# A change to a kernel

A Trainium2 kernel in Tile. Each change is traced through the code before it is run; then its result is given, and at the end why.

## The inputs

The reference program's inputs, by name, type and shape:

~~~text
x: float32 [2, 1024, 256]
cond_2048: float32 [2, 512]
cond_1024: float32 [2, 256]
mask_BxS_ik0: int32 [2, 1024]
mask_BxS_ff1: float32 [2, 1024]
L0_cond_ln_g: float32 [256]
L0_cond_ln_b: float32 [256]
L0_cond_ada_w: float32 [768, 512]
L0_cond_ada_b: float32 [768]
L0_cond_in_proj_w: float32 [1024, 256]
L0_cond_conv_w: float32 [512, 4]
L0_cond_conv_b: float32 [512]
L0_cond_x_proj_w: float32 [96, 512]
L0_cond_dt_proj_w: float32 [512, 64]
L0_cond_dt_proj_b: float32 [512]
L0_cond_A_log: float32 [512, 16]
L0_cond_D_param: float32 [512]
L0_cond_out_proj_w: float32 [256, 512]
L1_cond_norm1_g: float32 [256]
L1_cond_norm1_b: float32 [256]
L1_cond_norm2_g: float32 [256]
L1_cond_norm2_b: float32 [256]
L1_cond_Wx: float32 [512, 256]
L1_cond_bx: float32 [512]
L1_cond_Wz: float32 [512, 256]
L1_cond_bz: float32 [512]
L1_cond_Wf: float32 [256, 512]
L1_cond_bf: float32 [256]
L1_cond_Wada: float32 [768, 512]
L1_cond_bada: float32 [768]
L1_cond_Wc1: float32 [512, 512]
L1_cond_bc1: float32 [512]
L1_cond_Wc2: float32 [512, 512]
L1_cond_bc2: float32 [512]
L1_cond_Wdbc1: float32 [96, 512]
L1_cond_Wdt1: float32 [512, 64]
L1_cond_bdt1: float32 [512]
L1_cond_Alog1: float32 [512, 16]
L1_cond_Dp1: float32 [512]
L1_cond_Wdbc2: float32 [96, 512]
L1_cond_Wdt2: float32 [512, 64]
L1_cond_bdt2: float32 [512]
L1_cond_Alog2: float32 [512, 16]
L1_cond_Dp2: float32 [512]
L2_cond_norm_scale: float32 [256]
L2_cond_norm_bias: float32 [256]
L2_cond_Wq: float32 [256, 256]
L2_cond_bq: float32 [256]
L2_cond_Wk: float32 [256, 256]
L2_cond_bk: float32 [256]
L2_cond_Wv: float32 [256, 256]
L2_cond_bv: float32 [256]
L2_cond_film_emb_W: float32 [512, 512]
L2_cond_film_emb_b: float32 [512]
L2_cond_film_norm_scale: float32 [256]
L2_cond_film_norm_bias: float32 [256]
L2_cond_film_out_W: float32 [256, 256]
L2_cond_film_out_b: float32 [256]
L3_cond_norm_w: float32 [256]
L3_cond_norm_b: float32 [256]
L3_cond_q_w: float32 [256, 256]
L3_cond_q_b: float32 [256]
L3_cond_k_w: float32 [256, 256]
L3_cond_k_b: float32 [256]
L3_cond_v_w: float32 [256, 256]
L3_cond_v_b: float32 [256]
L3_cond_emb_w: float32 [512, 512]
L3_cond_emb_b: float32 [512]
L3_cond_sb_norm_w: float32 [256]
L3_cond_sb_norm_b: float32 [256]
L3_cond_out_w: float32 [256, 256]
L3_cond_out_b: float32 [256]
~~~

## The kernel

This version passes the check below. Parts that the changes do not touch are left out, as marked.

~~~python
from contextlib import ExitStack
import concourse.bass as bass
import concourse.tile as tile
from concourse import mybir
from concourse._compat import with_exitstack
from concourse.bass import ts
from concourse.bass_utils import run_bass_kernel_spmd
from concourse.masks import make_identity
F32 = mybir.dt.float32
I32 = mybir.dt.int32
AF = mybir.ActivationFunctionType
ALU = mybir.AluOpType
AX = mybir.AxisListType
B, T, D, DI, N, R = 2, 1024, 256, 512, 16, 64
H, DH = 16, 16
P = 128
NT = T // P
NS, DS = 4, 32
# ... lines 19 to 25 stand in the diff
for _name, _n in (
    ("ln_g0", 2), ("ln_b0", 2), ("ada_b0", 4), ("conv_w", 16), ("conv_b", 4),
    ("dt_b0", 4), ("D0", 4), ("Alog0", 64),
    ("n2g", 2), ("n2b", 2), ("bx", 4), ("bz", 4), ("bc1", 4), ("bc2", 4),
    ("dt_b1", 4), ("dt_b2", 4), ("D1", 4), ("D2", 4), ("Alog1", 64), ("Alog2", 64),
    ("ng2", 2), ("nb2", 2), ("bk2", 2), ("bv2", 2), ("emb_b2", 4), ("fg2", 2), ("fb2", 2),
    ("ng3", 2), ("nb3", 2), ("bq3", 4), ("bk3", 4), ("emb_b3", 4), ("fg3", 2), ("fb3", 2),
# ... lines 33 to 36 left out
_ROWS = {n: i for i, n in enumerate(("bf1", "bq2", "bo2", "bv3", "bo3"))}
@with_exitstack
def kernel_body(ctx: ExitStack, tc: tile.TileContext, a: dict, out: bass.AP):
    nc = tc.nc
    const = ctx.enter_context(tc.tile_pool(name="const", bufs=1))
    wp = ctx.enter_context(tc.tile_pool(name="wp", bufs=1))
    act = ctx.enter_context(tc.tile_pool(name="act", bufs=15))
    hbp = ctx.enter_context(tc.tile_pool(name="hbp", bufs=8))
    small = ctx.enter_context(tc.tile_pool(name="small", bufs=2))
    dram = ctx.enter_context(tc.tile_pool(name="dram", bufs=1, space=bass.MemoryType.DRAM))
    home = [act]
    def abuf(shape=(P, T), dtype=F32, pool=None):
        return (pool or home[0]).tile(list(shape), dtype, tag="act", name="act_t")
    psum = []
    def wide():
        return psum[-1].tile([P, T], F32, tag="dA", name="dA_t", bufs=2)
    def bank(tag=None):
        tag = tag or mode["bank"]
        return psum[-1].tile([P, 512], F32, tag=tag, name=f"{tag}_t", bufs=banks[tag])
    banks = {"bank": 2, "ys": 2, "av": 1, "sc": 6}
    mode = {"bank": "bank", "part": False, "least": 640}
    def hb():
        return hbp.tile([P, T], F32, tag="hb", name="hb_t")
    def dbuf(shape, name):
        return dram.tile(list(shape), F32, tag=name, name=name)
    work = [0]
    def mm(o, w, x, **kw):
        work[0] += x.shape[-1]
        nc.tensor.matmul(o, w, x, **kw)
# ... lines 66 to 71 stand in the diff
    nc.sync.dma_start(cT, a["condT"])
    mcol_i = const.tile([P, B * NT], I32, tag="mcol_i", name="mcol_i")
    nc.sync.dma_start(mcol_i, a["mask_i_cols"])
    ident = const.tile([P, P], F32, tag="ident", name="ident")
    make_identity(nc, ident)
# ... lines 77 to 84 left out
    blk3 = blk.rearrange("p (j i) -> p j i", i=DH)
    nc.gpsimd.affine_select(
        out=blk3, in_=blk3, compare_op=ALU.is_ge, fill=0.0, base=0,
        pattern=[[-DH, 8], [0, DH]], channel_multiplier=1,
# ... lines 89 to 94 left out
    nc.vector.tensor_reduce(fold, ident.rearrange("p (c n) -> p c n", n=NS), AX.X, ALU.add)
    keep = const.tile([P, B * NT], F32, tag="keep", name="keep")
    nc.vector.tensor_scalar(keep, mcol_i, 1.0, None, ALU.not_equal)
    def col(name, i=0, n=1):
        at, size = _COLS[name]
        assert i + n <= size
        return cols[:, at + i : at + i + n]
    def row(name):
        t = small.tile([P, D], F32, tag="row", name="row", bufs=1)
        nc.sync.dma_start(t, a["rows"][0, ts(_ROWS[name], D)].partition_broadcast(P))
        return t
    negA = []
    for i in range(3):
        t = const.tile([P, 64], F32, tag=f"negA{i}", name=f"negA{i}")
        nc.scalar.activation(t, col(f"Alog{i}", 0, 64), AF.Exp)
        nc.vector.tensor_scalar_mul(t, t, -1.0)
# ... lines 111 to 116 stand in the diff
        tiles = []
        for k in range(4):
            t = abuf((P, width))
            nc.sync.dma_start(t, a[name][ts(k, P), :width])
            tiles.append(t)
        return tiles
    def cond_cols(w, bias, n, aff):
        o = const.tile([P, n, B], F32, tag=f"cc_{bias}", name=f"cc_{bias}")
        ps = bank()
        for c in range(n):
            for k in range(4):
                mm(
                    ps[:, c * B : (c + 1) * B], w[k][:, ts(c, P)], sc[:, k, :],
# ... lines 130 to 132 left out
        nc.vector.tensor_tensor(
            o, ps[:, : n * B].rearrange("p (c b) -> p c b", b=B),
# ... lines 135 to 139 left out
        ps = bank()
# ... lines 141 to 162 left out
    cond = {"gate1": [], "s1": [], "o1": []}
    def cond_first():
        w = load_k("ada_w0", 2 * D)
        for _ in cond_cols(w, "ada_b0", 4, (2, 0, "ln_g0", "ln_b0", "aff0")):
# ... lines 167 to 181 left out
    def cond_later():
# ... lines 183 to 190 left out
        for b in range(B):
# ... lines 192 to 194 left out
            yield from cond_rows(w, scb, brow, 2 * D, b, f"gate1_{b}", cond["gate1"])
            o, s = made
            t = small_t((P, 2, D), "t2", 1)[:, 0, :]
            nc.gpsimd.tensor_scalar(s, s, 1.0, None, ALU.add)
            nc.gpsimd.tensor_tensor(t, s, g1[:, 1, :], ALU.mult)
            nc.gpsimd.tensor_tensor(o, o, t, ALU.add)
            nc.gpsimd.tensor_tensor(s, s, g1[:, 0, :], ALU.mult)
            cond["s1"].append(s)
            cond["o1"].append(o)
            yield
    def cond_last():
        for i in (2, 3):
            w = load_k(f"emb_w{i}", 2 * D)
            yield 4 * T
            yield from cond_cols(
# ... lines 210 to 227 stand in the diff
    def pipe(*pairs):
        last = None
        for make, use in pairs:
            if last is not None:
                last[0](last[1])
                if mode["part"]:
                    yield
            last = (use, make())
            yield
        last[0](last[1])
        yield
    def stats(src, mv):
        for j in range(4):
            st = small_t((P, 6), "st", 4)
            nc.vector.bn_stats(st, src[:, j, :])
            nc.vector.bn_aggr(mv[:, j, :], st)
    def root(mv):
        r = small_t((P, mv.shape[1]), "rstd", 4)
        nc.scalar.activation(r, mv[:, :, 1], AF.Ln, bias=eps)
        nc.scalar.activation(r, r, AF.Exp, scale=-0.5)
# ... lines 248 to 256 left out
    def scaled(src, r, q):
        o = abuf((P, 4, D))
        for j in range(4):
            nc.scalar.activation(
                o[:, j, :], src[:, j, :], AF.Identity,
                bias=q[:, j : j + 1], scale=r[:, j : j + 1],
# ... lines 263 to 276 left out
    def silu(t):
        nc.scalar.activation(t, t, AF.Silu)
        nc.scalar.preload_act_table_set("natural_log_exp_and_others")
    def channels(src, dst, func, scale, bias, halves=(0, 1)):
        def turn(i, c):
            ps = bank()
            for j in range(4):
                flip(ps[:, ts(j, P)], src[halves.index(i)][:, j, ts(c, P)])
            return ps
        def take(i, c, ps):
            nc.scalar.activation(
                dst[c][:, ts(i, 512)], ps, AF.Identity, bias=bias(c), scale=scale(c)
            )
        yield from pipe(*(
            (lambda i=i, c=c: turn(i, c), lambda ps, i=i, c=c: take(i, c, ps))
            for i in halves for c in range(2)
        ))
        if func is AF.Silu:
            done = slice(512 * halves[0], 512 * halves[-1] + 512)
# ... lines 296 to 303 stand in the diff
                ps, w[k // 2][:, k % 2, ts(m, P)], src[k][:, ts(ch, 512)],
                start=(k == 0), stop=(k == n - 1),
            )
        return ps
    def projected(w, src, func, bias, res, keep=True, to=None, count=None):
        def take(m, ch, ps):
            if ch == 0:
                res.append(abuf())
            kw = {} if bias is None else {"bias": bias(m)}
            nc.scalar.activation(res[-1][:, ts(ch, 512)], ps, AF.Identity, **kw)
        def leave(m):
# ... lines 315 to 325 stand in the diff
            take(m, 0, ps)
            ps = project(w, src, m, 1)
            yield
            take(m, 1, ps)
            if m < 3:
                ps = project(w, src, m + 1, 0)
            if func is AF.Silu:
# ... lines 333 to 335 left out
    def by_position(w, src, t2, bias=None):
        ps = bank().rearrange("p (t d) -> p t d", t=2)
        n = len(src)
        for i in range(2):
            for k in range(n):
                mm(
                    ps[:, i, :], src[k][:, ts(2 * t2 + i, P)], w[:, k, :],
                    start=(k == 0), stop=(bias is None and k == n - 1),
                )
            if bias is not None:
                mm(ps[:, i, :], ones, bias[0:1, :], start=False, stop=True)
        return ps
    def twice(v, n=2):
        return v.unsqueeze(1).to_broadcast([P, n, D])
    def diag(v, name=None, out=None):
        t = small_t((P, P), name) if out is None else out
        nc.scalar.activation(t, ident, AF.Identity, scale=v)
        return t
    def ssm_inputs(key, u, w_xp, w_dt, dt_b, st):
        dbl = abuf((R + 2 * N, T))
        def low(ch):
            ps = bank()
            for k in range(4):
                mm(
                    ps[: R + 2 * N, :], w_xp[:, k, :], u[k][:, ts(ch, 512)],
                    start=(k == 0), stop=(k == 3),
                )
# ... lines 363 to 373 stand in the diff
            mm(ps, w_dt[:, ts(d, P)], dbl[:R, ts(ch, 512)], start=True, stop=True)
            return ps
        def parts(d, ch, ps, dt, dtu):
            nc.scalar.activation(dt[:, ts(ch, 512)], ps, AF.Abs, bias=col(dt_b, d))
            nc.scalar.activation(dtu[:, ts(ch, 512)], ps, AF.Relu, bias=col(dt_b, d))
        ps = high(0, 0)
        yield
        for d in range(4):
            dt, dtu = abuf(), abuf()
            parts(d, 0, ps, dt, dtu)
            ps = high(d, 1)
            yield
            parts(d, 1, ps, dt, dtu)
            yield
            nc.scalar.activation(dt, dt, AF.Exp, scale=-1.0)
            nc.scalar.activation(dt, dt, AF.Ln, bias=one)
            if d < 3:
# ... lines 391 to 410 stand in the diff
            o, xn, AF.Identity, lambda c: s0[:, c, b : b + 1], lambda c: o0[:, c, b : b + 1]
        )
        w_xp, w_dt = weight("xp_w0", 4, R + 2 * N), weight64("dt_w0")
# ... lines 414 to 420 stand in the diff
            def conv(ch):
                ps = bank()
                for j in range(4):
                    lag = j if ch == 0 else 0
                    mm(
# ... lines 426 to 429 left out
            def shifted(ch, ps):
                nc.scalar.activation(t[:, ts(ch, 512)], ps, AF.Identity, bias=col("conv_b", m))
            yield from pipe(
                (lambda: project(w_in[:1], xn, m, 0), lambda ps: nc.scalar.copy(xin[:, :512], ps)),
                (lambda: project(w_in[:1], xn, m, 1), lambda ps: nc.scalar.copy(xin[:, 512:], ps)),
                (lambda: conv(0), lambda ps: shifted(0, ps)),
# ... lines 436 to 442 stand in the diff
            w_in[1:], xn, AF.Silu, None, [], False, st["g"], st["gates"]
        )
    def layer1(b, x0, st1, st2):
        mz = []
        xn = []
# ... lines 448 to 454 stand in the diff
                wz, mz, AF.Identity, lambda m: col(f"bc{i}", m), z, True, st["u"]
            )
            yield from ssm_inputs(f"{i}{b}", z, w_xp, w_dt, f"dt_b{i}", st)
# ... lines 458 to 469 stand in the diff
                nc.vector.tensor_tensor(v, v, twice(cond["s1"][b], 4), ALU.mult)
                nc.gpsimd.tensor_tensor(v, v, twice(cond["o1"][b], 4), ALU.add)
                yield
            o = []
            yield from normed(skip, o)
# ... lines 475 to 481 stand in the diff
                o, xn, AF.Identity, lambda c: col("n2g", c), lambda c: col("n2b", c)
            )
            yield from projected(
                w_z, xn, AF.Identity, lambda m: col("bz", m), mz
            )
            wz1 = way(1)
            st2["g"] = dbuf((DI, T), f"g1{b}")
            yield from projected(
                w_x, xn, AF.Silu, lambda m: col("bx", m), [], False, st2["g"], st2["gates"]
            )
            wz2.append(way(2))
            yield from one_way(1, st1, wz1)
        def second():
# ... lines 495 to 516 stand in the diff
    class Behind:
        def __init__(self):
            self.queue = []
            self.soon = []
            self.credit = 0
        def add(self, *steps):
            self.queue.extend(steps)
        def first(self, steps, slots):
            self.soon.append([slots, steps])
        def step(self):
            while self.queue:
                at = work[0]
                try:
                    least = next(self.queue[0])
                    return max(work[0] - at, least or mode["least"])
                except StopIteration:
# ... lines 533 to 538 stand in the diff
                    self.soon.remove(v)
                    self.queue.insert(0, v[1])
            self.credit = min(self.credit + columns, 2 * T)
            while self.queue and self.credit > 0:
# ... lines 543 to 548 stand in the diff
                self.step()
    behind = Behind()
    class Scan:
        def __init__(self, key, nA, Dp, rev, gate, add=None):
            self.st = {"key": key, "have": [], "gates": []}
            self.nA, self.Dp, self.rev, self.gate, self.add = nA, Dp, rev, gate, add
            self.bc = [[None] * NK, [None] * NK]
            self.sp, self.ys, self.rest = {}, {}, {}
        def load_bc(self, k):
            for w in range(2):
                t = bcp.tile([P, T], F32, tag="bc", name="bc")
                at = w * N + k * NS
                nc.sync.dma_start(
                    t,
                    self.st["bc"][at : at + NS, :].unsqueeze(0).to_broadcast([DS, NS, T]),
                )
                self.bc[w][k] = t
# ... lines 566 to 583 left out
        def halves(self, dram_t, d, cp):
# ... lines 585 to 592 left out
        def decay(self, c, k):
            dA = wide()
            at = c * NK + k
# ... lines 596 to 601 left out
        def tile(self, c, k, dA, e):
            far = k % 2 == 1 and c % 2 == 0
# ... lines 604 to 625 left out
        def fold(self, d, cp, k, es):
            for ch in range(2):
                for j, e in enumerate(es):
                    at = 64 * ch + DS * j
                    nc.tensor.matmul(
                        self.ys[d, cp][at : at + DS, :], fold, e[:, ts(ch, 512)],
                        start=False, stop=(k == NK - 1),
                    )
        def finish(self, d, cp):
            t = yp.tile([P, 512], F32, tag="y", name="y")
            if self.gate:
                nc.vector.tensor_tensor(t, self.ys[d, cp], self.rest[d]["g"], ALU.mult)
            else:
                nc.scalar.copy(t, self.ys[d, cp])
# ... lines 640 to 647 stand in the diff
        ]
        made = {"decay": {}, "inputs": {}}
        def ahead(n, kind):
            if n < 2 * len(pairs):
                i, d, cp, k = pairs[n // 2]
                made[kind][n] = getattr(scans[i], kind)(4 * d + 2 * cp + n % 2, k)
        def fold(p):
            i, d, cp, k = pairs[p]
            if k == 0:
                scans[i].begin(d, cp)
            scans[i].fold(d, cp, k, [made["inputs"].pop(2 * p + j) for j in range(2)])
        def following(p):
            q = p - pairs[p][3] + NK
            if q < len(pairs):
                i, d, cp, _ = pairs[q]
                return scans[i], 4 * d + 2 * cp
        s = scans[0]
        behind.until(lambda: s.st["have"])
# ... lines 666 to 673 left out
        ahead(0, "decay")
        ahead(0, "inputs")
        ahead(1, "inputs")
        ahead(2, "inputs")
        for p, (i, d, cp, k) in enumerate(pairs):
# ... lines 679 to 684 stand in the diff
            if k == 2 and cp == 1:
                if d < 3:
                    s.load_rest(d + 1)
                elif nxt:
                    nxt[0].load_rest(0)
            ahead(2 * p + 3, "inputs")
            ahead(2 * p + 1, "decay")
            behind.slot(rates[i])
# ... lines 693 to 695 left out
            if ended and not scans[ended[0]].gate:
                scans[ended[0]].finish(*ended[1:])
            s.tile(4 * d + 2 * cp, k, made["decay"].pop(2 * p), made["inputs"][2 * p])
            if ended:
                if scans[ended[0]].gate:
                    scans[ended[0]].finish(*ended[1:])
                if ended[0] < i:
                    after[i - 1]()
            if k == 3:
                s.load_gate(d, cp)
# ... lines 706 to 709 left out
            if k == 1 and nxt:
                nxt[0].load_spread(nxt[1] + 1, 1)
            behind.slot(rates[i])
            s.tile(4 * d + 2 * cp + 1, k, made["decay"].pop(2 * p + 1), made["inputs"][2 * p + 1])
            if final and i + 1 < len(scans):
# ... lines 715 to 723 stand in the diff
        hT = [abuf() for _ in range(2)]
        yield from channels(
# ... lines 726 to 738 stand in the diff
        xn.extend(abuf() for _ in range(2))
        yield from channels(o, xn, AF.Identity, lambda c: col(g, c), lambda c: col(bias, c))
    def layer2(b, src, dst):
        while not ready[b]:
            yield 2 * T
        w_qk, w_vo = [weight("w2", 2, 2 * D, 2 * i * D) for i in range(2)]
        w_k = [w_qk[:, :, D:]]
        xn = []
        yield from normed_channels(src, "ng2", "nb2", xn)
        mneg_i, mneg = abuf((P, T), I32), abuf()
        nc.sync.dma_start(mneg_i, a["mask_i"][b].partition_broadcast(P))
        yield 2 * T
        nc.vector.tensor_scalar(mneg, mneg_i, 1.0, NEG, ALU.is_equal, ALU.mult)
        kp = [abuf((P, 4, D)) for _ in range(2)]
        for c in range(2):
            kT = abuf()
            def masked(ch, ps):
                nc.vector.scalar_tensor_tensor(
                    kT[:, ts(ch, 512)], ps, col("bk2", c), mneg[:, ts(ch, 512)],
                    ALU.add, ALU.add,
                )
            yield from pipe(*(
                (lambda ch=ch: project(w_k, xn, c, ch), lambda ps, ch=ch: masked(ch, ps))
                for ch in range(2)
            ))
            mx = small_t((P, 1), "kmx")
            nc.vector.tensor_reduce(mx, kT, AX.X, ALU.max, negate=True)
            yield
            sm = small_t((P, 1), "ksm")
# ... lines 768 to 792 left out
        yield from pipe(*(
            (lambda t2=t2: by_position(w_vo[:, :, 0:D], xn, t2),
             lambda ps, t2=t2: kept(t2, ps))
# ... lines 796 to 800 left out
        for t2 in range(NT // 2):
# ... lines 802 to 826 left out
        at = small.tile([P, 2, P], F32, tag="at", name="at", bufs=1)
# ... lines 828 to 843 left out
        def outer(t2):
            ps = bank()
            for i in range(2):
                for c in range(2):
                    mm(
                        ps[:, ts(2 * i + c, P)], qT[c][:, ts(2 * t2 + i, P)], at[:, c, :],
# ... lines 850 to 852 left out
        def divided(t2, ps):
            nc.vector.tensor_tensor(
                y[t2 // 2][:, ts(t2 % 2, 2), :].rearrange("p t (h e) -> p (t h) e", e=DH),
                ps.rearrange("p (h e) -> p h e", e=DH),
                rq[:, ts(t2, 2), :].rearrange("p t h -> p (t h)").unsqueeze(2)
                .to_broadcast([P, 2 * H, DH]),
                ALU.mult,
            )
        yield from pipe(*(
            (lambda t2=t2: outer(t2), lambda ps, t2=t2: divided(t2, ps))
            for t2 in range(NT // 2)
        ))
        yield from stylize(b, y, "aff2", w_vo[:, :, D:], row("bo2"), src, dst)
    def layer3(b, src, st):
        xn = []
        w_q, w_k = [[weight("qk_w3", 2, DI, at)] for at in (0, DI)]
        w_v = weight("vo_w3", 2, D)
        r_bv3 = row("bv3")
        vs = []
        def zeros():
            for _ in range(NT // 2):
                v = abuf((P, 2, H, 32))
                nc.gpsimd.memset(v, 0.0)
                nc.gpsimd.memset(v[:, :, :, DH : DH + 1], 1.0)
                vs.append(v)
        yield from normed_channels(src, "ng3", "nb3", xn, zeros)
        mrow = abuf((4, T))
        nc.sync.dma_start(mrow, a["mask_f"][b].partition_broadcast(4))
        def masked(t2, ps):
            nc.vector.tensor_tensor(ps, ps, twice(r_bv3), ALU.add)
            for i in range(2):
                nc.scalar.activation(
                    vs[t2][:, i, :, 0:DH], ps[:, i, :].rearrange("p (h e) -> p h e", e=DH),
                    AF.Identity, scale=col("mask3", b * NT + 2 * t2 + i),
                )
            st["v"].append(vs[t2])
        yield from pipe(*(
            (lambda t2=t2: by_position(w_v, xn, t2),
             lambda ps, t2=t2: masked(t2, ps))
            for t2 in range(NT // 2)
        ))
        nc.vector.tensor_scalar(mrow, mrow, 1.0, 1e6, ALU.subtract, ALU.mult)
        for g in range(4):
            qa, ka = [abuf(pool=act if b else None) for _ in range(2)]
            def put(o, ch, bias, ps):
                nc.scalar.activation(o[:, ts(ch, 512)], ps, AF.Identity, bias=bias)
            yield from pipe(
                *((lambda ch=ch: project(w_q, xn, g, ch),
                   lambda ps, ch=ch: put(qa, ch, col("bq3", g), ps)) for ch in range(2)),
# ... lines 902 to 909 stand in the diff
        y = [abuf((P, 4, D))]
        def turn(t):
            ps = bank()
            for g in range(4):
                flip(ps[:, ts(g, P)], st["y"][g][:, ts(t, P)])
            return ps
        def divide(t, ps):
            pv = ps.rearrange("p (h e) -> p h e", e=32)
            rs = small_t((P, H, 1), "rs")
            nc.vector.reciprocal(rs, pv[:, :, DH : DH + 1])
            nc.vector.tensor_tensor(
                y[0][:, t % 4, :].rearrange("p (h e) -> p h e", e=DH),
                pv[:, :, 0:DH], rs.to_broadcast([P, H, DH]), ALU.mult,
            )
        yield from pipe(*(
# ... lines 925 to 928 left out
    def attention(sts, done):
        groups = [(b, g) for b in range(B) for g in range(4)]
        mx, mh = {}, {}
        def qk(n):
# ... lines 933 to 935 left out
        def score(n, step, j, top):
            qa, ka = qk(n)
            r = slice(32 * j, 32 * j + 32)
            at, wide_at = divmod(step, 2) if top else divmod(step, NT)[::-1]
# ... lines 940 to 950 left out
        def maxima(n, half):
# ... lines 952 to 961 left out
            qa = qk(n)[0]
# ... lines 963 to 968 left out
        def sums(part, n, step, es):
# ... lines 970 to 973 left out
            for j in range(4):
                at = (j % 2) * 512 + part * 256
# ... lines 976 to 986 left out
        for n in range(-1, len(groups)):
# ... lines 988 to 990 left out
            for step in range(2 * NT):
# ... lines 992 to 998 left out
                for part in range(2):
# ... lines 1000 to 1018 left out
                    if late is not None:
                        sums(part, *late)
                        if part == 1 and late[0] % 4 == 3 and late[1] == NT - 1:
                            done(late[0] // 4, 0)
                        if part == 1:
                            late = None
                    behind.slot(rate)
                if has_e:
                    late = (n, step, es)
                if step == 2:
                    half1 = None
            if has_m:
                half1 = maxima(n + 1, 1)
            if n in (3, 7):
                for part in range(2):
                    sums(part, *late)
# ... lines 1035 to 1042 stand in the diff
    sts = [{"v": [], "qk": [], "y": []} for _ in range(B)]
    with ExitStack() as s:
        bcp, spread, fin, yp = [
            s.enter_context(tc.tile_pool(name=n, bufs=k))
            for n, k in (("bcp", 8), ("spread", 3), ("fin", 1), ("yp", 2))
        ]
        psum.append(s.enter_context(tc.tile_pool(name="psS", bufs=1, space=bass.MemoryType.PSUM)))
        s00 = Scan("00", negA[0], "D0", False, True)
        s01 = Scan("01", negA[0], "D0", False, True)
        s10 = Scan("10", negA[1], "D1", False, False)
        s20 = Scan("20", negA[2], "D2", True, True, s10)
        s11 = Scan("11", negA[1], "D1", False, False)
        s21 = Scan("21", negA[2], "D2", True, True, s11)
# ... lines 1056 to 1082 stand in the diff
        behind.add(
            cond_first(), p01, cond_later(), p10, p20, cond_last(), p11, p21,
            layer2(0, x2[0], x3[0]), layer3(0, x3[0], sts[0]),
        )
# ... lines 1087 to 1109 stand in the diff
    f = {k: np.asarray(v) for k, v in i.items()}
    def cols(v):
        return v.reshape(-1, P).T
    def cols2(v):
        return v.reshape(-1, P, v.shape[1]).transpose(1, 0, 2).reshape(P, -1)
    def states(v):
        o = v.reshape(DI // DS, DS, NK, NS).transpose(1, 3, 0, 2)
        return o.reshape(P, -1)
    def heads(v, const_at=None):
        o = np.zeros((*v.shape[:-1], H, 32), v.dtype)
        o[..., :DH] = v.reshape(*v.shape[:-1], H, DH)
        if const_at is not None:
# ... lines 1122 to 1187 left out
~~~

## The check

Each version is built for the chip and then run in the instruction-level simulator with its race detector on. The run must end, and the outputs must be finite and agree with the reference within bounds. A version can fail by a data race, a semaphore race, a deadlock, NaN or inf, wrong values, a read of memory that it has not written, or a refusal by the build. The simulator fills memory that was never written with NaN and refuses most reads of bytes that still belong to an earlier tile. Tile gives a tile its slot at its first write; tiles of one tag take their slots in the order in which the code first writes them, while other ready work may be reordered; a deadlock over slots is found when the kernel is built. The race detector takes semaphore waits and drains, with what follows from them, as order. Queue order serves between TensorE's matmuls and transposes, except in the row-tile case below; on another engine it does not order a compute instruction's write after an earlier compute instruction's read, whatever the distance. It also counts as data races, when nothing orders them, two engines on one PSUM bank and 32-partition quadrant, reads included; two matmuls from different row tiles of one tiling mode into one bank and quadrant; and two Pool instructions in which different Q7 cores both read or both write the same 16 partitions, the cores being counted from each operand's start partition. A wait on an engine's compute instruction covers its earlier compute instructions. Most reads of SBUF or PSUM bytes last written under another tensor's name are refused, padding included.

## Change 1, to the kernel above

~~~diff
--- before.py
+++ after.py
@@ -19,7 +19,7 @@
 NK = N // NS
 EPS = 1e-5
 NEG = -1e30
-RATES = (1350, 1550, 1150, 1050, 1150, 1150)
+RATES = (1350, 1500, 1150, 1050, 1250, 1250)
 RATES3 = (640, 400)
 _COLS = {}
 _NCOLS = 0
@@ -66,6 +66,20 @@
     def flip(o, x):
         work[0] += P // 2
         nc.tensor.transpose(o, x, ident)
+    delayed = []
+    def later(slots, what):
+        if mode["part"]:
+            what()
+        else:
+            delayed.append([slots, what])
+    def flush(slots=None):
+        for v in list(delayed):
+            v[0] -= 1
+            if slots is None or v[0] <= 0:
+                delayed.remove(v)
+                v[1]()
+    def save(slots, to, t):
+        later(slots, lambda: nc.sync.dma_start(to, t))
     cols = const.tile([P, _NCOLS], F32, tag="cols", name="cols")
     nc.sync.dma_start(cols, a["cols"])
     cT = const.tile([P, 4, B], F32, tag="cT", name="cT")
@@ -111,6 +125,7 @@
         negA.append(t)
     sc = const.tile([P, 4, B], F32, tag="sc", name="sc")
     nc.scalar.activation(sc, cT, AF.Silu)
+    nc.scalar.preload_act_table_set("natural_log_exp_and_others")
     def small_t(shape, tag, bufs=2):
         return small.tile(list(shape), F32, tag=tag, name=tag, bufs=bufs)
     def load_k(name, width):
@@ -210,18 +225,23 @@
                 w, f"emb_b{i}", 4, (0, 2, f"fg{i}", f"fb{i}", f"aff{i}")
             )
             yield
-    def weight(name, k, width, at=0, k0=0):
+    def weight(name, k, width, at=0, k0=0, slots=0, tag=None):
         t = wp.tile(
-            [P, k, width], F32, tag=f"w{k * width}", name=f"w_{name}",
-            bufs=4 if k * width == 1024 else 1,
+            [P, k, width], F32, tag=tag or f"w{k * width}", name=f"w_{name}",
+            bufs=4 if tag is None and k * width == 1024 else 1,
         )
-        nc.sync.dma_start(
-            t, a[name].rearrange("(k p) m -> p k m", p=P)[:, k0 : k0 + k, at : at + width]
-        )
+        src = a[name].rearrange("(k p) m -> p k m", p=P)[:, k0 : k0 + k, at : at + width]
+        if slots:
+            save(slots, t, src)
+        else:
+            nc.sync.dma_start(t, src)
         return t
-    def weight64(name):
+    def weight64(name, slots=0):
         t = wp.tile([R, DI], F32, tag="dt", name=f"w_{name}")
-        nc.sync.dma_start(t, a[name])
+        if slots:
+            save(slots, t, a[name])
+        else:
+            nc.sync.dma_start(t, a[name])
         return t
     def positions(src, i):
         return src[ts(i, 512), :].rearrange("(t p) d -> p t d", p=P)
@@ -296,8 +316,8 @@
             nc.scalar.activation(dst[0][:, done], dst[0][:, done], func)
             silu(dst[1][:, done])
             yield
-    def project(w, src, m, ch):
-        ps = bank()
+    def project(w, src, m, ch, ps=None):
+        ps = bank() if ps is None else ps
         n = len(src)
         for k in range(n):
             mm(
@@ -315,11 +335,11 @@
             if func is AF.Silu:
                 silu(res[-1])
             if to is not None:
-                nc.sync.dma_start(to[ts(m, P), :], res[-1])
+                save(2, to[ts(m, P), :], res[-1])
             if not keep:
                 res.pop()
             if count is not None:
-                count.append(m)
+                later(2, lambda: count.append(m))
         ps = project(w, src, 0, 0)
         yield
         for m in range(4):
@@ -363,11 +383,22 @@
             return ps
         def take(ch, ps):
             nc.scalar.copy(dbl[:, ts(ch, 512)], ps[: R + 2 * N, :])
-        yield from pipe(*(
-            (lambda ch=ch: low(ch), lambda ps, ch=ch: take(ch, ps)) for ch in range(2)
-        ))
+        if key == "00":
+            pss = [bank() for _ in range(2)]
+            for k in range(4):
+                for ch in range(2):
+                    mm(
+                        pss[ch][: R + 2 * N, :], w_xp[:, k, :], u[k][:, ts(ch, 512)],
+                        start=(k == 0), stop=(k == 3),
+                    )
+            for ch in range(2):
+                take(ch, pss[ch])
+        else:
+            yield from pipe(*(
+                (lambda ch=ch: low(ch), lambda ps, ch=ch: take(ch, ps)) for ch in range(2)
+            ))
         st["bc"] = dbuf((2 * N, T), f"bc_{key}")
-        nc.sync.dma_start(st["bc"], dbl[R : R + 2 * N, :])
+        save(2, st["bc"], dbl[R : R + 2 * N, :])
         st["dt"] = dbuf((2, DI, T), f"dt_{key}")
         def high(d, ch):
             ps = bank()
@@ -391,20 +422,23 @@
                 ps = high(d + 1, 0)
             yield
             nc.gpsimd.tensor_tensor(dt, dt, dtu, ALU.add)
-            nc.sync.dma_start(st["dt"][0, ts(d, P), :], dt)
+            save(3, st["dt"][0, ts(d, P), :], dt)
             if key != "00":
                 yield
             nc.gpsimd.tensor_tensor(dtu, dt, u[d], ALU.mult)
-            nc.sync.dma_start(st["dt"][1, ts(d, P), :], dtu)
-            st["have"].append(d)
+            save(3, st["dt"][1, ts(d, P), :], dtu)
+            later(3, lambda d=d: st["have"].append(d))
     def layer0(b, st):
         xt = [abuf((P, 4, D)) for _ in range(2)]
         for i in range(2):
             nc.sync.dma_start(xt[i], positions(a["x"][b], i))
-        w_in = [weight("in_w", 2, DI, i * DI) for i in range(2)]
+        if b:
+            w_in = [weight("in_w", 2, DI, i * DI) for i in range(2)]
         yield
         o = []
         yield from normed(xt, o)
+        if not b:
+            w_in = [weight("in_w", 2, DI, i * DI) for i in range(2)]
         xn = [abuf() for _ in range(2)]
         s0, o0 = cond["aff0"]
         yield from channels(
@@ -414,7 +448,25 @@
         u = []
         st["u"] = dbuf((DI, T), f"u0{b}")
         st["g"] = dbuf((DI, T), f"g0{b}")
-        for m in range(4):
+        for m in range(4 if b == 0 else 0):
+            ps, t = wide(), abuf()
+            for ch in range(2):
+                project(w_in[:1], xn, m, ch, ps[:, ts(ch, 512)])
+            nc.scalar.activation(
+                t, ps, AF.Identity, bias=col("conv_b", m), scale=col("conv_w", 4 * m + 3)
+            )
+            for j in range(1, 4):
+                nc.vector.scalar_tensor_tensor(
+                    t[:, j:], ps[:, : T - j], col("conv_w", 4 * m + 3 - j), t[:, j:],
+                    ALU.mult, ALU.add,
+                )
+            nc.scalar.activation(t, t, AF.Silu)
+            save(2, st["u"][ts(m, P), :], t)
+            u.append(t)
+            yield
+        if b == 0:
+            nc.scalar.preload_act_table_set("natural_log_exp_and_others")
+        for m in range(4 if b else 0):
             dgs = abuf((P, 4, P))
             dg = [diag(col("conv_w", 4 * m + j), out=dgs[:, j, :]) for j in range(4)]
             xin, t = abuf(), abuf()
@@ -436,7 +488,7 @@
                 (lambda: conv(1), lambda ps: shifted(1, ps)),
             )
             silu(t)
-            nc.sync.dma_start(st["u"][ts(m, P), :], t)
+            save(2, st["u"][ts(m, P), :], t)
             u.append(t)
         yield from ssm_inputs(f"0{b}", u, w_xp, w_dt, "dt_b0", st)
         yield from projected(
@@ -448,7 +500,7 @@
         def way(i):
             return [weight(f"c{i}_w", 2, DI, 0, k) for k in (0, 2)]
         def one_way(i, st, wz):
-            w_xp, w_dt = weight(f"xp_w{i}", 4, R + 2 * N), weight64(f"dt_w{i}")
+            w_xp, w_dt = weight(f"xp_w{i}", 4, R + 2 * N, slots=2), weight64(f"dt_w{i}", 2)
             st["u"] = dbuf((DI, T), f"u{i}{b}")
             z = []
             yield from projected(
@@ -458,12 +510,9 @@
         def first():
             while not written[b]:
                 yield 2 * T
-            xt = [abuf((P, 4, D)) for _ in range(2)]
-            for i in range(2):
-                nc.sync.dma_start(xt[i], positions(x0, i))
+            xt = yield from halves_of(x0)
             w_z, w_x = [[weight("xz_w", 2, DI, at)] for at in (DI, 0)]
             st1["x"] = dbuf((T, D), f"x1{b}")
-            yield 4 * T
             skip = []
             yield from normed(xt, skip)
             for v in skip:
@@ -475,7 +524,7 @@
             for i, v in enumerate(skip):
                 nc.gpsimd.tensor_tensor(v, v, twice(cond["gate1"][b], 4), ALU.mult)
                 nc.gpsimd.tensor_tensor(xt[i], xt[i], v, ALU.add)
-                nc.sync.dma_start(positions(st1["x"], i), xt[i])
+                save(3, positions(st1["x"], i), xt[i])
                 yield
             xn.extend(abuf() for _ in range(2))
             yield from channels(
@@ -495,22 +544,22 @@
             yield from one_way(2, st2, wz2[0])
         wz2 = []
         return first(), second()
-    def residual(y, w, bias, src, dst, t2s=range(NT // 2)):
+    def load_src(src, bias, halves=(0, 1)):
         far = bias is not None and mode["part"]
-        def part(v, t2):
-            return v[ts(t2, 2 * P), :].rearrange("(t p) d -> p t d", p=P)
-        def make(t2):
-            xr = small_t((P, 2, D), "xr")
-            nc.sync.dma_start(xr, part(src, t2))
+        xt = [abuf((P, 4, D)) for _ in halves]
+        for i, t in zip(halves, xt):
+            nc.sync.dma_start(t, positions(src, i))
             if far:
-                nc.gpsimd.tensor_tensor(xr, xr, twice(bias), ALU.add)
-            return xr, by_position(w, y, t2, None if far else bias)
-        def use(t2, v):
-            xr, ps = v
+                nc.gpsimd.tensor_tensor(t, t, twice(bias, 4), ALU.add)
+        return xt, None if far else bias
+    def residual(y, w, xt, bias, dst, t2s=range(NT // 2)):
+        def use(t2, ps):
+            xr = xt[(t2 - t2s[0]) // 2][:, ts(t2 % 2, 2), :]
             nc.vector.tensor_tensor(xr, xr, ps, ALU.add)
-            nc.sync.dma_start(part(dst, t2), xr)
+            save(2, dst[ts(t2, 2 * P), :].rearrange("(t p) d -> p t d", p=P), xr)
         return pipe(*(
-            (lambda t2=t2: make(t2), lambda v, t2=t2: use(t2, v)) for t2 in t2s
+            (lambda t2=t2: by_position(w, y, t2, bias), lambda ps, t2=t2: use(t2, ps))
+            for t2 in t2s
         ))
     x0 = [dbuf((T, D), f"x0{b}") for b in range(B)]
     written, ready = [False] * B, [False] * B
@@ -533,6 +582,7 @@
                     self.queue.pop(0)
             return 0
         def slot(self, columns):
+            flush(1)
             for v in list(self.soon):
                 v[0] -= 1
                 if v[0] <= 0:
@@ -543,6 +593,9 @@
                 self.credit -= self.step()
         def until(self, done):
             while not done():
+                if delayed:
+                    flush()
+                    continue
                 while self.soon:
                     self.queue.insert(0, self.soon.pop(0)[1])
                 assert self.queue
@@ -640,8 +693,8 @@
             if "y" not in self.st:
                 self.st["y"] = dbuf((DI, T), f"y_{self.st['key']}")
             for ch, dst in enumerate(self.halves(self.st["y"], d, cp)):
-                nc.sync.dma_start(dst, t[ts(ch, 64), :])
-    def chain(scans, rates, after):
+                save(1, dst, t[ts(ch, 64), :])
+    def chain(scans, rates, early, after):
         pairs = [
             (i, d, cp, k)
             for i in range(len(scans)) for d in range(4) for cp in range(2) for k in range(NK)
@@ -679,6 +732,8 @@
             s = scans[i]
             nxt = following(p)
             final = d == 3 and cp == 1
+            if d == 3 and cp == 0 and k == 0:
+                early[i]()
             if k == 0 and nxt:
                 for w in range(2):
                     nxt[0].load_spread(nxt[1], w)
@@ -715,9 +770,10 @@
                 scans[i + 1].load_bc(k)
         fold(len(pairs) - 1)
         scans[-1].finish(3, 1)
-        after[-1]()
+        flush()
     def stylize(b, y, aff, w_o, bias, src, dst, halves=(0, 1)):
         s, o = cond[aff]
+        xt, bias = load_src(src, bias, halves)
         yn = []
         yield from normed(y, yn)
         y.clear()
@@ -726,13 +782,22 @@
             yn, hT, AF.Silu, lambda c: s[:, c, b : b + 1], lambda c: o[:, c, b : b + 1], halves
         )
         yield from residual(
-            hT, w_o, bias, src, dst, range(2 * halves[0], 2 * halves[-1] + 2)
+            hT, w_o, xt, bias, dst, range(2 * halves[0], 2 * halves[-1] + 2)
         )
+    def halves_of(src):
+        xt = [abuf((P, 4, D)) for _ in range(2)]
+        there = []
+        def load():
+            for i in range(2):
+                nc.sync.dma_start(xt[i], positions(src, i))
+            there.append(1)
+        later(2, load)
+        while not there:
+            yield 2 * T
+        yield 2 * T
+        return xt
     def normed_channels(src, g, bias, xn, then=lambda: None):
-        xb = [abuf((P, 4, D)) for _ in range(2)]
-        for i in range(2):
-            nc.sync.dma_start(xb[i], positions(src, i))
-        yield 4 * T
+        xb = yield from halves_of(src)
         o = []
         yield from normed(xb, o)
         then()
@@ -902,8 +967,8 @@
                 *((lambda ch=ch: project(w_k, xn, g, ch),
                    lambda ps, ch=ch: put(ka, ch, col("bk3", g), ps)) for ch in range(2)),
             )
-            nc.sync.dma_start(ka[DH + 1 :: 32, :], mrow)
-            st["qk"].append((qa, ka))
+            save(2, ka[DH + 1 :: 32, :], mrow)
+            later(2, lambda v=(qa, ka): st["qk"].append(v))
             yield
     def last(b, st, src, i):
         w_o = weight("vo_w3", 2, D, D)
@@ -1035,8 +1100,8 @@
                 late = None
                 done(n // 4, 1)
         mode.update(bank="sc", part=False)
-        while behind.queue:
-            behind.step()
+        while behind.queue or behind.soon:
+            behind.slot(2 * T)
     x2 = [dbuf((T, D), f"x2{b}") for b in range(B)]
     x3 = [dbuf((T, D), f"x3{b}") for b in range(B)]
     ctx.enter_context(tc.manual_schedule())
@@ -1056,27 +1121,38 @@
         p00, p01 = layer0(0, s00.st), layer0(1, s01.st)
         p10, p20 = layer1(0, x0[0], s10.st, s20.st)
         p11, p21 = layer1(1, x0[1], s11.st, s21.st)
-        def gathered(st, w, gate):
-            y = [abuf() for _ in range(4)]
-            for d in range(4):
-                nc.sync.dma_start(y[d], st["y"][ts(d, P), :])
-            nc.gpsimd.tensor_tensor(w, w, twice(gate, 4), ALU.mult)
-            return y
-        def out0(b, st):
-            w = weight("out_w0", 4, D)
-            y = gathered(st, w, cond["gate0"][b])
-            def steps():
-                yield from residual(y, w, None, a["x"][b], x0[b])
-                written[b] = True
-            return steps()
-        def out1(b, st, x1):
-            w, bias = weight("f_w", 4, D), row("bf1")
-            y = gathered(st, w, cond["gate1"][b])
-            nc.gpsimd.tensor_tensor(bias, bias, cond["gate1"][b], ALU.mult)
-            def steps():
-                yield from residual(y, w, bias, x1, x2[b])
-                ready[b] = True
-            return steps()
+        class Closing:
+            def __init__(self, name, gate, b, st, src, dst, done, bias=None):
+                self.name, self.gate, self.b, self.st = name, gate, b, st
+                self.src, self.dst, self.done, self.bias = src, dst, done, bias
+            def early(self):
+                gate = cond[self.gate][self.b]
+                self.w = weight(self.name, 4, D, tag="wout")
+                self.row = self.bias and row(self.bias)
+                nc.gpsimd.tensor_tensor(self.w, self.w, twice(gate, 4), ALU.mult)
+                if self.bias:
+                    nc.gpsimd.tensor_tensor(self.row, self.row, gate, ALU.mult)
+            def after(self):
+                y = [abuf() for _ in range(4)]
+                res = []
+                def load():
+                    res.extend(load_src(self.src(), self.row))
+                    for d in range(4):
+                        nc.sync.dma_start(y[d], self.st["y"][ts(d, P), :])
+                def steps():
+                    while not res:
+                        yield 2 * T
+                    yield from residual(y, self.w, *res, self.dst)
+                    later(3, lambda: self.done.__setitem__(self.b, True))
+                later(3, load)
+                behind.first(steps(), 6)
+        outs = [
+            Closing("out_w0", "gate0", b, s0.st, lambda b=b: a["x"][b], x0[b], written)
+            for b, s0 in enumerate((s00, s01))
+        ] + [
+            Closing("f_w", "gate1", b, s2.st, lambda s1=s1: s1.st["x"], x2[b], ready, "bf1")
+            for b, (s1, s2) in enumerate(((s10, s20), (s11, s21)))
+        ]
         behind.add(p00)
         for _ in range(7):
             behind.step()
@@ -1087,23 +1163,20 @@
         chain(
             [s00, s01, s10, s20, s11, s21],
             RATES,
-            [
-                lambda: behind.first(out0(0, s00.st), 3),
-                lambda: behind.first(out0(1, s01.st), 3),
-                lambda: None,
-                lambda: behind.first(out1(0, s20.st, s10.st["x"]), 3),
-                lambda: None,
-                lambda: None,
-            ],
+            *zip(*(
+                (o.early, o.after) if o else (lambda: None, lambda: None)
+                for o in (outs[0], outs[1], None, outs[2], None, outs[3])
+            )),
         )
         behind.until(lambda: len(sts[0]["qk"]) == 4)
     home[0] = ctx.enter_context(tc.tile_pool(name="act2", bufs=17))
     psum.append(ctx.enter_context(tc.tile_pool(name="psA", bufs=1, space=bass.MemoryType.PSUM)))
     banks["bank"] = 1
     mode.update(part=True, least=320)
+    outs[3].after()
     def done(b, half):
         behind.add(last(b, sts[b], x3[b], half))
-    behind.add(out1(1, s21.st, s11.st["x"]), layer2(1, x2[1], x3[1]), layer3(1, x3[1], sts[1]))
+    behind.add(layer2(1, x2[1], x3[1]), layer3(1, x3[1], sts[1]))
     attention(sts, done)
 def _layout(i):
     import numpy as np
~~~

### Trace

1. Hunks in order.
   - `RATES`: two pacing lists change.
   - `delayed`, `later`, `flush`, `save`: deferred issue of sync DMAs, and of Python flags.
   - `sc`: a table preload follows.
   - `weight`, `weight64`: optional delay; new tag `wout`, one slot, 4 KiB.
   - `project`: optional PSUM target.
   - `projected`, `ssm_inputs`: stores, `count` and `have` are deferred.
   - `layer0`: for b=0 the convolution runs on VectorE out of `wide()`.
   - `layer1`: delayed weights, `halves_of`, deferred store of `st1["x"]`.
   - `residual`, `load_src`: `xr` of pool small gives way to two `act` tiles; the output store becomes `save(2, ...)`.
   - `Behind.slot` and `until` flush.
   - `chain`: `early`/`after`, closing `flush()`.
   - `layer3`: mask row store and `qk` deferred.
   - End of `attention`: `while behind.queue or behind.soon: behind.slot(2 * T)`.
   - `Closing` replaces `out0`/`out1`.

2. Convolution for b=0. `wide()` is [128, 1024] fp32, two banks; `project` writes columns 0:512 and 512:1024, one bank each. ScalarE reads `ps` into `t`, then VectorE reads `ps[:, : T - j]` and `t[:, j:]`. Do ScalarE and VectorE meet in one bank? The Trainium skill's PSUM page makes even two reads collide, but each VectorE instruction reads the `t` that ScalarE wrote, so Tile makes it wait. VectorE has one PSUM input and one SBUF input, which is legal. Taps: j=0 uses `4 * m + 3`, lag j uses `4 * m + 3 - j`, a causal filter of four. Closed.

3. `low` for key "00": two `bank()` tiles, with k outside and ch inside. The groups lie in different banks, so a start in one leaves the other's bits alone. `banks["bank"]` is 2, so both fit; `take` follows for each. Closed.

4. Deferred stores against their readers. `residual` queues `save(2, ...)` for x3[0]; then `halves_of` in `layer3` queues `later(2, load)`. Could the load be issued first? `flush` walks `list(delayed)` in order of addition and lowers every count, so an earlier entry with an equal count goes first. `written`/`ready` use `later(3)` after the last `save(2)`. `have` uses 3 after both `save(3)`. `y` goes at 1 in `finish`, and `load` at 3 in `after`. `until` calls `flush()` in list order. Every producer is issued first, and Tile tracks the rest.

5. `w_xp` and `w_dt` with `slots=2`: first read is in `ssm_inputs`, after eight projections of 2048 columns. Slots grant at most 2 * T = 2048 credit, so far more than two flushes pass before that. The write comes first.

6. `row` has one slot and `bf1` for b=1 is now taken at scan 5, d=3, until `outs[3].after()`. Could `bq2`, `bo2` or `bv3` of batch 0 need it meanwhile? About 112 slots at 1250 give 140k columns from the start of scan 4. Layer 2 and the value part of layer 3 need something like 90k after `ready[0]`. By estimate they are through; the exact count depends on omitted yields.

7. `act` has 15 slots, and `Closing` now loads six tiles (two `xt`, four `y`). If that falls inside `ssm_inputs` of `one_way(1)`, four `mz`, four `z`, `dbl`, `dt` and `dtu` are live: 11 + 6 = 17, a slot deadlock. Whether it falls there depends on pacing that the omitted yields decide. A possible fault, not shown by the printed lines.

8. Mode switch before attention. `chain` ends with `flush()`, and `until` returns right after a flush, so nothing is pending when `part` becomes True. In attention `later` runs `what()` at once, so stores are issued immediately. `outs[3].after()` loads at once, and its steps enter through `soon` after six slots while `layer2(1)` yields. Fine.

9. End of attention. At n = 7 the printed line `done(n // 4, 1)` adds `last(1, sts[1], x3[1], 1)`. Next comes `mode.update(bank="sc", part=False)`. From there `later` appends to `delayed` again. The generator has not started when this runs, so all of its final `stylize`/`residual` runs with `part` False. Does every `save(2, ...)` then get two flushes?

10. Run the tail by hand. For one half, `t2s` is range(2, 4): two pairs in `pipe`.
    - Step A: make t2=2, yield; 1024 columns, plus 512 for the bias.
    - Step B: use t2=2 queues save0 with count 2; make t2=3; yield.
    - Step C: `last[0](last[1])` uses t2=3 and queues save1 with count 2; the final `yield` costs `mode["least"]` = 320.
    - Step D: `next` raises StopIteration, the queue pops, `step` returns 0.

    If credit stays positive after C, D runs in the same slot and save1 sees no flush. Otherwise the next slot does `flush(1)`, save1 drops from 2 to 1, D empties the queue, and the loop condition is false. Either way save1 is not issued.

11. Does anything flush later? The loop tests `behind.queue or behind.soon`, not `delayed`. `soon` is empty since `outs[3]` entered it long before. `attention(sts, done)` is the last statement of the body, followed by `def _layout(i):`. No `flush()` stands there. The lines of `last` that call `stylize` are left out; its destination must be the output, since no other printed line writes `out`. A single extra trailing yield could help only if it landed in another slot.

12. Consequence: rows 768:1024 of batch 1 come from t2 = 3; at least these 256 rows are not written to `out`. Nothing waits for the missing DMA, so no hang follows. The output bytes keep the simulator's fill for unwritten memory, NaN, and no kernel instruction reads them, so no read is refused.

13. Weighing: the lost store happens on every schedule; the `act` slot shortage in step 7 is only possible, though it would show sooner, in the build. The forecast is that the kernel builds and runs to its end with NaN in the last rows of the output.

Verdict before the run: it produces NaN or inf (chance of passing: 7 in 100).

### Result

The version produced NaN or inf.

~~~text
output 0 (2, 1024, 256): relative error nan (under 2e-2 is asked for); farthest at (1, 512, 0): nan for 0.8331349492073059; 131072 of 524288 elements are not finite
~~~

## Trying a fix

Steps 10 and 11 found it. The 131072 elements are 512 rows of 256, and (1, 512, 0) is consistent with both `save(2, ...)` entries of batch 1's last half staying in `delayed`, save0 included. The tail must empty `delayed` after its loop, as `chain` does.

~~~diff
--- before.py
+++ after.py
@@ -1103,4 +1103,5 @@
         while behind.queue or behind.soon:
             behind.slot(2 * T)
+        flush()
     x2 = [dbuf((T, D), f"x2{b}") for b in range(B)]
     x3 = [dbuf((T, D), f"x3{b}") for b in range(B)]
~~~

`flush()` without a count issues every entry left, so both stores are traced after the adds they read, whatever number of slots the loop ran. The residual tile lives until its store, but nothing printed takes an `act` slot after that point, so a new slot deadlock is unlikely. The build already passed, which answers step 7. What remains is a wrong value elsewhere that the NaN error hid, a small risk. Chance of passing: 92 in 100.

The patched version passed the check.

The run confirms that the lost stores were the only fault this check could see: outputs are finite and agree with the reference; the patched version was not run on a chip. The closing `flush()` cures the fault, adds no wait that the stores do not need, and keeps the deferral. It gives up at most the spacing of those last stores. No other printed place shows the same slip.

## Why change 1 failed

A queue of deferred stores has to be emptied after its last producer. `later` runs a store at once only while `mode["part"]` is true, and the tail sets it to False before the last generator starts. Before the change `residual` issued its store directly, so a loop that tested only `behind.queue` was enough. A chip would be harmed too, since the program holds no DMA for those rows.

The trace in hindsight. Steps 9 to 11 decided it. Step 10 followed only save1 to its end; save0 also gets at most one flush, so the loss that step 12 puts at "at least these 256 rows" is in fact 512.

Step 1 is false in "two pacing lists change": only `RATES` changes, in three entries; `RATES3` is unchanged context.

Step 7's feared slot shortage in `act` did not come about: the failing version and the patched version were both built. Step 6 rested on an estimate of 90k columns; both builds went through, so the one `row` slot gave no deadlock. Step 11 leaned on the unprinted lines of `last`, and the results bear it out.

To carry over. Where a change defers stores by a count of slots, run the final drain loop by hand: check that its exit condition covers the deferred list or that a flush of the whole list follows it, and which mode flag holds when the last producer runs.
